# A change to a kernel

A Trainium2 kernel in raw Bass. Each change is traced through the code before it is run; then its result is given, and at the end why.

## The inputs

From the reference program:

~~~python
kernel_name = 'mk_flamingo_gated_d1_seqx_r4_aa39e7'
~~~

The reference program's inputs, by name, type and shape:

~~~text
x: float32 [4, 512, 256]
ctx_1024: float32 [4, 512, 256]
g_xattn: float32 [1]
g_ffn: float32 [1]
L0_ffn_router_w: float32 [8, 256]
L0_ffn_rg: float32 [8, 256, 1024]
L0_ffn_ru: float32 [8, 256, 1024]
L0_ffn_rd: float32 [8, 1024, 256]
L0_ffn_sg: float32 [256, 2048]
L0_ffn_su: float32 [256, 2048]
L0_ffn_sd: float32 [2048, 256]
~~~

## The kernel

This version passes the check below. Parts that the changes do not touch are left out, as marked.

~~~python
from contextlib import ExitStack
import concourse.bass as bass
from concourse import mybir
ALU = mybir.AluOpType
ACT = mybir.ActivationFunctionType
F32 = mybir.dt.float32
F16 = mybir.dt.float16
I32 = mybir.dt.int32
AX_X = mybir.AxisListType.X
P = 128
BIG = 1e30
BIG_ROW = 1000.0
LN_EPS = 1e-5
RMS_EPS = 1.1920928955078125e-07
CAPACITY_FACTOR = 1.25
Y_SCALE = 64.0
W_SCALE = 256.0
A_SCALE = 16.0
LAG = 2
WARM_UP = 32
def flamingo_dtw_moe(nc, x, folded, g_xattn, g_ffn, router_w, rg, ru, rd, sg, su, sd, out, stop=None):
    B, SEQ, H = x.shape
    E, _, IR = rg.shape
    IS = sg.shape[1]
    T = B * SEQ
    W = T // P
    NJ = P // B
    KC = H // P
    NI = SEQ // P
    HALF = SEQ // 2
    NP = NJ // 2
    BW = SEQ // NP
    CW = BW + 1
    SKEW = 2
    S = HALF + SKEW * (NP - 1)
    ROWS = [32, 32, 64, 64, 64]
    RC = max(ROWS)
    NC = len(ROWS)
    ROW_0 = [sum(ROWS[:m]) for m in range(NC)]
    PER_BANK = [P * 2 // n for n in ROWS]
    PARTS = [(m, q) for m in range(NC) for q in range(BW // PER_BANK[m])]
    PARTS_TO = [sum(m <= c for m, _ in PARTS) for c in range(NC)]
    WQ = 4
    NW = BW // WQ
    CAP = int(CAPACITY_FACTOR * T / E)
    NG = 4
    WG = W // NG
    GT = WG * P
    NO_SLOT = 4 * E * CAP
    IC, IC_E = IS // P, IR // P
    TILES_E = [(m, min(P, CAP - m)) for m in range(0, CAP, P)]
    EX_STORES = 16 * 3
    ORDER = [1, 2, 0, 3]
    JOBS = [("shared", g) for g in ORDER[:2]] + [("expert", e) for e in range(E)] + [("shared", g) for g in ORDER[2:]]
    CHUNKS = [(n, kind, i, c) for n, (kind, i) in enumerate(JOBS) for c in range(IC if kind == "shared" else IC_E)]
    NCH = len(CHUNKS)
    FIRST_CHUNK = [next(q for q, ch in enumerate(CHUNKS) if ch[0] == n) for n in range(len(JOBS))] + [NCH]
    PIECE = 1024
    PIECES = 3 * KC * IR // PIECE
    split_at = {}
    for e in range(E):
# ... lines 62 to 65 left out
    LATE_TURN = 2
    ROUTER_FROM = 4
    BASE_AT = ROUTER_FROM + 5
    router_stages = {ROUTER_FROM: (0,), ROUTER_FROM + 1: (1,), ROUTER_FROM + 2: (2,), ROUTER_FROM + 3: (3, 4),
                     BASE_AT: (5,), BASE_AT + 1: (6, 7), BASE_AT + 2: (8,)}
    OUT_SCALE = 1.0 / (A_SCALE * W_SCALE)
    assert [n for _, n in TILES_E] == [P, P, P // 2]
    assert NJ == 32 and H == 2 * P and SEQ == 4 * P and W == 16
    with ExitStack() as stack:
        def sb(name, shape, dt=F32):
            return stack.enter_context(nc.sbuf_tensor(name, shape, dt))
        def sem(name):
            return stack.enter_context(nc.semaphore(name))
        bank = [stack.enter_context(nc.psum_tensor(f"bank{i}", [P, 512], F32)) for i in range(8)]
        X = sb("x_rows", [P, W, H])
        region_a = sb("region_a", [P, 3 * KC * T])
        region_c = sb("region_c", [P, W * H])
        region_d = sb("region_d", [P, BW * (S + 2) // 2])
        region_e = sb("region_e", [P, (S + 2) * CW])
        region_f = sb("region_f", [P, (S + 1) * CW])
# ... lines 86 to 92 left out
        table = region_e[:, :].rearrange("p (s c) -> p s c", c=CW)
        cost = region_f[:, :].rearrange("p (s c) -> p s c", c=CW)
        halves = BW * S // 2
        is_left = region_d[:, 0:halves].bitcast(F16).rearrange("p (w s) -> p w s", w=BW)
        no_up = region_e[:, 0:halves].bitcast(F16).rearrange("p (w s) -> p w s", w=BW)
        leave = region_f[:, 0:halves].bitcast(F16).rearrange("p (w s) -> p w s", w=BW)
        leave_b = region_f[:, halves:2 * halves].bitcast(F16).rearrange("p (w s) -> p w s", w=BW)
        entered = region_e[:, halves:halves + BW * HALF // 2].bitcast(F16).rearrange("p (w i) -> p w i", w=BW)
        left = region_e[:, 0:BW * HALF // 2].bitcast(F16).rearrange("p (w i) -> p w i", w=BW)
        pathT = region_d[:, 0:W * SEQ // 2].bitcast(F16).rearrange("p (n w b j) -> p n w b j", n=NI, w=W, b=B)
# ... lines 103 to 117 left out
        slots = nc.dram_tensor("slots", (E * CAP, 2 * H), F16).ap()
        ex_rows = nc.dram_tensor("ex_rows", (E * CAP, H), F32).ap()
        exT = sb("exT", [P, 2, 2 * KC, CAP], F16)
# ... lines 121 to 145 left out
        ctx_norm = sb("ctx_norm", [P, HALF])
        raw = sb("raw", [P, 2, PIECE])
        picked = raw[:, 0, :].rearrange("p (r d n) -> p r d n", r=2, d=2)
        end_pick = raw[:, 1, 0:NP * BW].rearrange("p (s w) -> p s w", w=BW)
        ends = raw[:, 1, NP * BW:NP * BW + 8 * CW].rearrange("p (n w) -> p n w", w=CW)
        ln_norm = sb("ln_norm", [P, 2, W])
        lane_norm = sb("lane_norm", [P, BW])
        sq_dump = sb("sq_dump", [P, 2, H])
# ... lines 154 to 168 left out
        at_pos = sb("at_pos", [P, NP])
# ... lines 170 to 197 left out
        min_done = sem("min_done")
        scan_done = sem("scan_done")
# ... lines 200 to 219 left out
        prod_ready = sem("prod_ready")
        picked_done = sem("picked_done")
        summed = sem("summed")
        clamped = sem("clamped")
        skewed = [sem(f"skewed{m}") for m in range(NC)]
        raw_loaded = [sem(f"raw_loaded{i}") for i in range(2)]
        masks_done = sem("masks_done")
        offers_done = sem("offers_done")
        offers_ready = sem("offers_ready")
        forced_done = sem("forced_done")
        leave_parts = sem("leave_parts")
        leave_done = sem("leave_done")
        on_path_done = sem("on_path_done")
        raw_hi_done = sem("raw_hi_done")
        raw_scaled = sem("raw_scaled")
        raw_lo_done = sem("raw_lo_done")
        router_loaded = sem("router_loaded")
        zeros_set = sem("zeros_set")
        slots_zeroed = sem("slots_zeroed")
# ... lines 239 to 278 left out
            def __init__(self, semaphore):
                self.semaphore, self.n = semaphore, 0
            def link(self, eng, instruction):
                self.n += 1
                instruction.then_inc(self.semaphore, 1)
                eng.wait_ge(self.semaphore, self.n)
            def mark(self, instruction):
                self.n += 1
                instruction.then_inc(self.semaphore, 1)
                return self.n
        def store_expert(sp, e):
            full = sum(n == P for _, n in TILES_E)
            r = e * CAP
            sp.wait_ge(ex_out_moved, 2 * (e + 1))
            sp.dma_start(ex_rows[r:r + full * P, :].rearrange("(m p) h -> p m h", p=P),
                         ex_out[:, e % 2, 0:full, :]).then_inc(ex_stored, 16)
            m, n = TILES_E[full]
            for c in range(2):
                sp.dma_start(ex_rows[r + m:r + m + n, c * P:(c + 1) * P],
                             ex_out[c * n:(c + 1) * n, e % 2, full, 0:P]).then_inc(ex_stored, 16)
        def raw_piece(n):
            m, r = divmod(n, 4)
            if m == 2:
                return sd[4 * r * P:4 * (r + 1) * P, :].rearrange("(i p) h -> p i h", p=P)
            k, half = divmod(r, 2)
            return (sg, su)[m][k * P:(k + 1) * P, half * PIECE:(half + 1) * PIECE]
        def split_piece(n, z):
            m, r = divmod(n, 4)
            if m == 2:
                return down16[:, z, 4 * r:4 * (r + 1), :].rearrange("p i h -> p (i h)")
            k, half = divmod(r, 2)
            return gu16[:, m, z, k, half * PIECE:(half + 1) * PIECE]
        def group_of_bank(n):
            g, c = divmod(n, 2)
            return NW - 1 - g, c
        PAIRS = [g * WG // 2 + c for g in ORDER for c in range(WG // 2)]
        GROUPS_FOR = [NW - 1] * (W // 4) + [NW] * (W // 4)
        def half(t, h):
            return t.rearrange("p (g w) -> p g w", g=NG)[:, slice(1, 3) if h == 0 else slice(0, NG, NG - 1), :]
        @block.sync
        def _(sp):
            sp.dma_start(X[:, :, :], x.rearrange("b (l w) h -> (b l) w h", w=W)).then_inc(x_loaded, 16)
            sp.dma_start(ctx_rows, folded.rearrange("b d (c p) h -> p (b d c) h", p=P)).then_inc(ctx_loaded, 16)
            for n, g in enumerate((g_xattn, g_ffn)):
                sp.dma_start(gates[:, n:n + 1], g.partition_broadcast(P)).then_inc(small_loaded, 16)
            for k in range(KC):
                sp.dma_start(rw[:, k, :], router_w[:, k * P:(k + 1) * P].rearrange("e p -> p e"),
                             allow_slow_non_contiguous=True).then_inc(router_loaded, 16)
            for m in range(NC):
                sp.wait_ge(dist_done, PARTS_TO[m])
                if m == 0:
                    sp.wait_ge(pads_set, 3)
                    sp.wait_ge(border_set, 1)
                for j in range(NP):
                    r = 2 + ROW_0[m] + SKEW * j
                    sp.dma_start(table[j:P:NP, r:r + ROWS[m], :], dist[j:P:NP, m % 2, 0:ROWS[m], :]).then_inc(skewed[m], 16)
            sp.wait_ge(dist_done, len(PARTS))
            for n in range(12):
                if n >= 2:
                    sp.wait_ge(raw_lo_done, n - 1)
                sp.dma_start(raw[:, n % 2, :] if n < 8 else raw[:, n % 2, :].rearrange("p (i h) -> p i h", h=H),
                             raw_piece(n)).then_inc(raw_loaded[n % 2], 16)
            sp.wait_ge(zeros_set, 1)
            for n in range(E * CAP // P):
                sp.dma_start(slots[n * P:(n + 1) * P, :], end_pick[:, :, :].rearrange(
                    "p s w -> p (s w)")[:, 0:H].bitcast(F16)).then_inc(slots_zeroed, 16)
            def load_expert(u):
                e, m = divmod(u, 3)
                src = (rg[e], ru[e], rd[e])[m].rearrange("(k p) i -> p k i", p=P)
                sp.dma_start(ex_raw[u % 2].rearrange("p (k i) -> p k i", k=src.shape[1]), src).then_inc(ex_raw_loaded[u % 2], 16)
            sp.wait_ge(pathT_ready, 2 * NW)
            load_expert(0)
            sp.wait_ge(x2_done, W // 2)
            load_expert(1)
            tiles_full = sum(n == P for _, n in TILES_E)
            sp.wait_ge(ex_lo_done, KC)
            load_expert(2)
            sp.wait_ge(scattered, 16 * 2 * W)
            for e in range(E):
                if e:
                    sp.wait_ge(exT_ready, 2 * e)
                r = e * CAP
                sp.dma_start(ex_in[:, 0:tiles_full, :, :], slots[r:r + tiles_full * P, :].rearrange(
                    "(m p) (z h) -> p m z h", p=P, z=2)).then_inc(ex_in_loaded, 16)
                for m, n in TILES_E[tiles_full:]:
                    sp.dma_start(ex_in[0:n, m // P, :, :], slots[r + m:r + m + n, :].rearrange(
                        "p (z h) -> p z h", z=2)).then_inc(ex_in_loaded, 16)
                for u in range(max(3 * e + 2, 3), min(3 * e + 5, 3 * E)):
                    sp.wait_ge(ex_lo_done, (u - 1) * KC)
                    load_expert(u)
                if e:
                    store_expert(sp, e - 1)
            store_expert(sp, E - 1)
            outs = out.rearrange("b (l w) h -> (b l) w h", w=W)
            for k, g in enumerate(ORDER):
                sp.wait_ge(shared_added, 2 * (k + 1))
                sp.wait_ge(routed_added, 2 * WG * (k + 1))
                sp.dma_start(outs[:, g * WG:(g + 1) * WG, :], X[:, g * WG:(g + 1) * WG, :]).then_inc(stored, 16)
            sp.wait_ge(stored, 16 * NG)
        @block.gpsimd
        def _(pool):
            pool.memset(ident[:, :], 0.0).then_inc(consts, 1)
            pool.memset(ident16[:, :], 0.0).then_inc(consts, 1)
            pool.memset(ones[:, :], 1.0).then_inc(consts, 1)
            pool.memset(ln_eps[:, :], LN_EPS).then_inc(consts, 1)
# ... lines 384 to 386 left out
            pool.wait_ge(consts, 6)
            pool.tensor_scalar(iota_less[:, :], iota[:, :], 0.5, None, ALU.subtract).then_inc(consts, 1)
            for m in (ident, ident16):
                pool.affine_select(out=m[:, :], in_=m[:, :], compare_op=ALU.not_equal, fill=1.0,
# ... lines 391 to 402 left out
            pool.wait_ge(lane_norm_ready, 1)
            pool.memset(region_e[:, 0:(SKEW * (NP - 1) + 2) * CW], 0.0).then_inc(pads_set, 1)
            pool.memset(region_e[:, (HALF + 2) * CW:(S + 2) * CW], 0.0).then_inc(pads_set, 1)
            pool.wait_ge(pads_set, 2)
            pool.memset(table[:, 0, 0:1], BIG).then_inc(pads_set, 1)
            pool.wait_ge(norm_ready, 1)
            pool.memset(cost[:, 0, 1:CW], BIG).then_inc(top_set, 1)
            pool.wait_ge(lane_norm_done, 1)
            pool.wait_ge(ctx_norm_done, 2)
            n_sum = 0
            for n, (m, q) in enumerate(PARTS):
                V, R = PER_BANK[m], ROWS[m]
# ... lines 415 to 421 left out
                        pool.wait_ge(summed, n_sum)
                    pool.tensor_tensor(total, total, part, ALU.add).then_inc(summed, 1)
                    n_sum += 1
            for n in range(12):
                pool.wait_ge(raw_scaled, n + 1)
                pool.tensor_tensor(split_piece(n, 1), raw[:, n % 2, :], split_piece(n, 0), ALU.subtract).then_inc(raw_lo_done, 1)
            pool.memset(earlier[:, :], 1.0).then_inc(consts, 1)
            pool.memset(rms_eps[:, :], RMS_EPS).then_inc(consts, 1)
            pool.memset(goes_on[:, :, :], 1.0).then_inc(consts, 1)
# ... lines 431 to 435 left out
            pool.memset(goes_on[:, :, 0:1], 0.0).then_inc(consts, 1)
            pool.affine_select(out=earlier[:, :], in_=earlier[:, :], compare_op=ALU.is_gt, fill=0.0,
                               base=0, pattern=[[1, P]], channel_multiplier=-1).then_inc(consts, 1)
            pool.wait_ge(masks_done, 2)
            for w in range(BW):
                pool.tensor_tensor(leave[:, w, :], is_left[:, w, :], iota[:, :], ALU.mult).then_inc(leave_parts, 1)
                pool.tensor_tensor(leave_b[:, w, :], no_up[:, w, :], iota_less[:, :], ALU.mult).then_inc(leave_parts, 1)
            pool.wait_ge(leave_done, 1)
            pool.memset(end_pick[:, :, :], 0.0).then_inc(zeros_set, 1)
            for b in range(B):
                pool.wait_ge(ctx_hi_done, b + 1)
                s = slice(b * NI, (b + 1) * NI)
                pool.tensor_tensor(ctx16[:, 1, s, :], ctx_rows[:, s, :], ctx16[:, 0, s, :],
                                   ALU.subtract).then_inc(ctx_lo_done, 1)
            pool.wait_ge(slots_zeroed, 16 * (E * CAP // P))
            pool.wait_ge(y_lo_done, NG)
            pool.wait_ge(y_hi_done, NG)
            pool.wait_ge(to_slot_done, 1)
# ... lines 454 to 468 left out
        def _(act):
            def move_yT(n):
                act.wait_ge(yT_ready, 2 * n + 1)
                act.activation(yT[:, ORDER[n], 0, :, :], bank[6][:, :].bitcast(F16).rearrange("p (k n) -> p k n", k=KC),
                               ACT.Copy).then_inc(yT_moved_act, 1)
            def move_pathT(g):
                for n in (2 * g, 2 * g + 1):
                    q, c = group_of_bank(n)
                    f, v = divmod(WQ * q, W)
                    src = bank[n % 4][:, :].rearrange("p (w b l) -> p w b l", w=WQ, b=B)
                    act.wait_ge(pathT_ready, n + 1)
                    act.activation(pathT[:, c, v:v + WQ, :, f:NJ:2], src[:, :, :, 0:NP], ACT.Copy).then_inc(pathT_moved, 1)
                    act.activation(pathT[:, 2 + c, W - WQ - v:W - v, :, 1 - f:NJ:2], src[:, ::-1, :, NJ - 1:NP - 1:-1],
                                   ACT.Copy).then_inc(pathT_moved, 1)
            def move_ctxT(n):
                b, k = divmod(n, KC)
                act.wait_ge(ctxT_ready, n + 1)
                act.activation(ctxT[:, k, b * SEQ:(b + 1) * SEQ], bank[n % 4][:, :], ACT.Copy).then_inc(ctxT_moved, 1)
            act.wait_ge(consts, 4)
            act.wait_ge(bn_done, 1)
# ... lines 489 to 491 left out
            for n in range(KC * W // 4):
                q, k = divmod(n, KC)
                act.wait_ge(lnT_ready, n + 1)
                for f in range(2):
                    w = W * f + 4 * q
                    act.activation(lnT[:, k, w:w + 4, :, 0:NP],
                                   bank[4 + n % 4][:, :].rearrange("p (w b j f) -> p f w b j", w=4, b=B, f=2)[:, f],
                                   ACT.Copy, scale=-2.0).then_inc(lnT_moved_act, 1)
            act.wait_ge(ln1_done, W)
            for w in range(W):
# ... lines 502 to 506 left out
            for n in range(len(PARTS) + 1):
                if n < len(PARTS):
                    V = PER_BANK[PARTS[n][0]]
                    act.wait_ge(prod_ready, n + 1)
                    if n >= 2:
                        act.wait_ge(clamped, n - 1)
                        act.wait_ge(dist_done, n - 1)
                    for d, mine in enumerate((chain0, chain1)):
                        act.activation(picked[:, n % 2, d, :].rearrange("p (w i) -> p w i", w=V),
                                       bank[1 + n % 3][:, :].rearrange("p (w d i) -> p d w i", w=V, d=2)[:, d],
                                       ACT.Copy, scale=mine).then_inc(picked_done, 1)
                if n:
                    r = n - 1
                    m, q = PARTS[r]
                    V = PER_BANK[m]
# ... lines 522 to 524 left out
                    if q == 0 and m >= 2:
                        act.wait_ge(skewed[m - 2], 16 * NP)
                    act.activation(dist[:, m % 2, 0:ROWS[m], 1 + V * q:1 + V * (q + 1)].rearrange("p i w -> p w i"),
                                   picked[:, r % 2, 0, :].rearrange("p (w i) -> p w i", w=V), ACT.Sqrt).then_inc(dist_done, 1)
            for n in range(12):
                act.wait_ge(raw_loaded[n % 2], 16 * (n // 2 + 1))
                act.activation(split_piece(n, 0), raw[:, n % 2, :], ACT.Copy, scale=W_SCALE).then_inc(raw_hi_done, 1)
                act.activation(raw[:, n % 2, :], raw[:, n % 2, :], ACT.Copy, scale=W_SCALE).then_inc(raw_scaled, 1)
            act.wait_ge(router_loaded, 16 * KC)
            act.activation(rw16[:, 0, :, :], rw[:, :, :], ACT.Copy, scale=W_SCALE).then_inc(rw_hi_done, 1)
            act.wait_ge(small_loaded, 32)
            act.activation(tanhs[:, :], gates[:, :], ACT.Tanh).then_inc(tanh_done, 1)
            act.wait_ge(leave_done, 1)
            for b in range(B):
                s = slice(b * NI, (b + 1) * NI)
                act.activation(ctx16[:, 0, s, :], ctx_rows[:, s, :], ACT.Copy).then_inc(ctx_hi_done, 1)
            for g in range(NW):
                move_pathT(g)
            for h in range(2):
                if h:
                    for n in range(2):
                        move_yT(n)
                act.wait_ge(bn2_done, h + 1)
                act.activation(half(rstd[:, 0, :], h), half(mv[:, :, 1], h), ACT.Sqrt, bias=ln_eps[:, 0:1]).then_inc(std2_done, 1)
                for n in (2 * h, 2 * h + 1):
                    s = slice(ORDER[n] * WG, (ORDER[n] + 1) * WG)
                    act.wait_ge(yn_done, (n + 1) * WG)
                    act.activation(y16[:, s, 0, :], yn[:, s, :], ACT.Copy).then_inc(y_hi_done, 1)
            act.wait_ge(msq_done, 1)
            act.activation(msq[:, 1, :], msq[:, 0, :], ACT.Sqrt, scale=1.0 / Y_SCALE ** 2, bias=rms_eps[:, 0:1]).then_inc(rms_done, 1)
            for q in range(NCH + 1):
                if q < NCH:
# ... lines 557 to 561 left out
                    act.activation(gated[q % 2][:, 0:cols], bank[q % 2][:, 0:cols], ACT.Silu,
                                   scale=1.0 / (Y_SCALE * W_SCALE)).then_inc(silu_done, 1)
                if q >= 1:
                    r = q - 1
                    cols = GT if CHUNKS[r][1] == "shared" else CAP
                    act.wait_ge(gated_done, q)
                    if r >= 4:
                        act.wait_ge(down_done, r - 3)
                    act.activation(act16[:, r % 4, 0, 0:cols], act32[r % 2][:, 0:cols], ACT.Copy).then_inc(act_hi_done, 1)
                if q == LATE_TURN:
                    for n in range(2, NG):
                        move_yT(n)
                if q == ROUTER_FROM:
                    act.wait_ge(shifted, 1)
                    act.activation(probs[:, :, :], probs[:, :, :], ACT.Exp).then_inc(exp_done, 1)
                for e, j in split_at.get(q, ()):
# ... lines 578 to 584 left out
                    act.activation(ex_gu[e % 2][:, 0, j * PIECE:(j + 1) * PIECE],
                                   ex_raw[m % 2][:, k * PIECE:(k + 1) * PIECE], ACT.Copy,
                                   scale=W_SCALE).then_inc(ex_hi_done, 1)
                if q in turn_at:
                    e = turn_at[q]
                    act.wait_ge(exT_ready, 2 * e + 1)
                    act.activation(exT[:, e % 2, 0:KC, :], bank[6][:, :].bitcast(F16)[:, 0:KC * CAP].rearrange(
                        "p (k n) -> p k n", k=KC), ACT.Copy).then_inc(exT_moved_act, 1)
                job = next((n for n in range(len(JOBS)) if FIRST_CHUNK[n + 1] + LAG - 1 == q), None)
                if job is not None and JOBS[job][0] == "expert":
# ... lines 595 to 598 left out
                    act.activation(ex_out[:, e % 2, 0:2, :], bank[4][:, :].rearrange("p (m h) -> p m h", m=2),
                                   ACT.Copy).then_inc(ex_out_moved, 1)
                    act.activation(ex_out[:, e % 2, 2, 0:P], bank[5][:, 0:P], ACT.Copy).then_inc(ex_out_moved, 1)
        @block.vector
        def _(dve):
            step = Count(dve_step)
            def link(instruction):
                step.link(dve, instruction)
# ... lines 607 to 623 left out
            nc.vector.tensor_scalar(dist[:, :, :, 0].rearrange("p m i -> p (m i)"), iota[:, 0:2 * RC], 0.0, border,
                                    ALU.is_ge, ALU.mult).then_inc(border_set, 1)
            dve.wait_ge(x_loaded, 16)
            for w in range(W):
# ... lines 628 to 635 left out
            for w in range(W):
                nc.vector.tensor_scalar(ln1[:, w, :], X[:, w, :], mv[:, w, 0:1], rstd[:, 1, w:w + 1],
                                        ALU.subtract, ALU.mult).then_inc(ln1_done, 1)
            link(nc.vector.memset(spread, 0.0))
            for f in range(2):
# ... lines 641 to 656 left out
            dve.wait_ge(norm_ready, 1)
            nc.vector.tensor_scalar(ctx_norm[:, :], bank[0][:, 0:HALF], chain0, None, ALU.mult).then_inc(ctx_norm_done, 1)
            dve.wait_ge(ctx_norm_done, 1)
            nc.vector.scalar_tensor_tensor(out=ctx_norm[:, :], in0=bank[0][:, HALF:SEQ], scalar=chain1,
                                           in1=ctx_norm[:, :], op0=ALU.mult, op1=ALU.add).then_inc(ctx_norm_done, 1)
            dve.wait_ge(lane_norm_ready, 1)
            nc.vector.tensor_copy(lane_norm[:, :], bank[4][:, 0:BW]).then_inc(lane_norm_done, 1)
            link(nc.vector.tensor_scalar(cost[:, 0, 0:1], border, -1.0, BIG, ALU.mult, ALU.add))
            dve.wait_ge(top_set, 1)
            to_next = [l - (l % NP > 0) for l in range(NJ)]
            for s in range(S):
                if s in ROW_0:
                    dve.wait_ge(skewed[ROW_0.index(s)], 16 * NP)
                if s:
                    dve.wait_ge(scan_done, s)
                nc.vector.tensor_tensor(table[:, s, 1:CW], cost[:, s, 1:CW], cost[:, s, 0:BW],
                                        ALU.min).then_inc(min_done, 1)
                dve.wait_ge(min_done, s + 1)
                if s:
                    dve.wait_ge(shift_done, s)
                nc.vector.tensor_tensor_scan(out=cost[:, s + 1, :], data0=table[:, s, :], data1=table[:, s + 2, :],
                                             initial=BIG, op0=ALU.min, op1=ALU.add).then_inc(scan_done, 1)
                nc.vector.stream_shuffle(table[:, s + 1, 0:1], cost[:, s, BW:CW], to_next).then_inc(shift_done, 1)
            dve.wait_ge(scan_done, S)
            dve.wait_ge(shift_done, S)
            dve.wait_ge(skewed[NC - 1], 16 * NP)
            at_left = cost[:, 1:S + 1, 0:BW].rearrange("p s w -> p w s")
            at_diag = cost[:, 0:S, 0:BW].rearrange("p s w -> p w s")
            at_up = cost[:, 0:S, 1:CW].rearrange("p s w -> p w s")
            least = table[:, 0:S, 1:CW].rearrange("p s w -> p w s")
            nc.vector.tensor_tensor(is_left, at_left, least, ALU.is_lt).then_inc(masks_done, 1)
            dve.wait_ge(raw_lo_done, 12)
            link(nc.vector.tensor_tensor(end_pick[:, :, :], cost[:, HALF:HALF + SKEW * (NP - 1) + 1:SKEW, 1:CW],
                                         at_pos[:, :].unsqueeze(2).broadcast_to((P, NP, BW)), ALU.mult))
            dve.wait_ge(masks_done, 1)
            nc.vector.tensor_tensor(no_up, at_up, at_diag, ALU.is_ge).then_inc(masks_done, 1)
            last_meet = step.mark(nc.vector.tensor_reduce(ends[:, 0, 0:BW], end_pick[:, :, :].rearrange("p s w -> p w s"),
                                                          AX_X, ALU.add))
            beside = [NJ - 1 - l if l < NP else l for l in range(NJ)]
# ... lines 696 to 758 left out
            def keep_last(w):
                return step.mark(v.tensor_copy(last_back[:, w, :], back[:, (w + 1) % 2, HALF:HALF + SKEW * (NP - 1) + 1:SKEW]))
            step.mark(v.memset(back[:, :, 0:1], 0.0))
            link(v.tensor_copy(back[:, 0, 1:S + 1], iota[:, :]))
            dve.wait_ge(masks_done, 2)
            for w in range(BW):
                a = w % 2
                step.mark(v.tensor_tensor(pick[:, 0, :], no_up[:, w, :], back[:, a, 0:S], ALU.mult))
# ... lines 767 to 804 left out
            v.tensor_tensor(forced, outside[:, 0, :].unsqueeze(2).broadcast_to((P, BW, NP)),
                            at_last[:, :].unsqueeze(1).broadcast_to((P, BW, NP)), ALU.mult).then_inc(forced_done, 1)
            dve.wait_ge(leave_parts, 2 * BW)
            link(v.tensor_tensor(leave, leave, leave_b, ALU.max))
            dve.wait_ge(forced_done, 1)
            last_cells = leave[:, :, HALF - 1:S:SKEW]
            v.tensor_tensor(last_cells, last_cells, forced, ALU.max).then_inc(leave_done, 1)
            dve.wait_ge(leave_done, 1)
            def mark_left(w):
                v.tensor_scalar(left[:, w, :], iota_row[:, :], left_after[:, w:w + 1], None, ALU.is_lt).then_inc(on_path_done, 1)
            def after_group(w):
                return step.mark(v.tensor_tensor(left_after[:, w:w + WQ], leave_at[:, w:w + WQ], outside[:, 1, w:w + WQ], ALU.add))
# ... lines 817 to 833 left out
            nc.vector.scalar_tensor_tensor(out=rw16[:, 1, :, :], in0=rw[:, :, :], scalar=W_SCALE,
                                           in1=rw16[:, 0, :, :], op0=ALU.mult, op1=ALU.subtract).then_inc(rw_lo_done, 1)
            def normalise(h):
                dve.wait_ge(std2_done, h + 1)
# ... lines 838 to 842 left out
                for n in (2 * h, 2 * h + 1):
                    for w in range(ORDER[n] * WG, (ORDER[n] + 1) * WG):
                        nc.vector.tensor_scalar(yn[:, w, :], X[:, w, :], mv[:, w, 0:1], rstd[:, 1, w:w + 1],
                                                ALU.subtract, ALU.mult).then_inc(yn_done, 1)
                if h:
                    link(nc.vector.tensor_tensor(msq[:, 0, :], mv[:, :, 1], rstd[:, 1, :], ALU.mult))
                    nc.vector.tensor_tensor(msq[:, 0, :], msq[:, 0, :], rstd[:, 1, :], ALU.mult).then_inc(msq_done, 1)
            def low_half(n):
                s = slice(ORDER[n] * WG, (ORDER[n] + 1) * WG)
                dve.wait_ge(y_hi_done, n + 1)
                dve.wait_ge(yn_done, (n + 1) * WG)
                nc.vector.tensor_tensor(y16[:, s, 1, :], yn[:, s, :], y16[:, s, 0, :], ALU.subtract).then_inc(y_lo_done, 1)
            def move_yT(n):
                dve.wait_ge(yT_ready, 2 * n + 2)
                nc.vector.tensor_copy(yT[:, ORDER[n], 1, :, :], bank[7][:, :].bitcast(F16).rearrange("p (k n) -> p k n", k=KC))\
                    .then_inc(yT_moved_dve, 1)
# ... lines 859 to 885 left out
            def over_e(row):
                return row.unsqueeze(1).broadcast_to(all_e)
# ... lines 888 to 949 left out
            def add_routed(n):
                w = ORDER[n // WG] * WG + n % WG
                for k in range(2):
                    dve.wait_ge(gathered[ORDER[n // WG]], 16 * 2 * WG)
                    if k:
                        dve.wait_ge(routed_added, 2 * n + 1)
                    nc.vector.scalar_tensor_tensor(out=X[:, w, :], in0=gathered_rows[:, w, k, :],
                                                   scalar=per_tok[:, 3 + k, w:w + 1], in1=X[:, w, :],
                                                   op0=ALU.mult, op1=ALU.add).then_inc(routed_added, 1)
            def add_shared(g):
                for h in range(2):
                    w = g * WG + 2 * h
                    nc.vector.scalar_tensor_tensor(out=X[:, w:w + 2, :], in0=bank[4 + h][:, :].rearrange(
                        "p (w h) -> p w h", w=2), scalar=out_gate[:, 0:1], in1=X[:, w:w + 2, :],
                        op0=ALU.mult, op1=ALU.add).then_inc(shared_added, 1)
# ... lines 965 to 1009 left out
        def _(pe):
            def warm_up(products):
                for _ in range(products):
                    pe.matmul(bank[7][:, 0:P], ident[:, :], ident[:, :], start=True, stop=True)
# ... lines 1014 to 1043 left out
            def lane_norms():
                pe.wait_ge(spread_done, 2)
                pe.wait_ge(ln_norm_turned, 1)
                for f in range(2):
                    o = bank[4][:, W * f:W * (f + 1)]
                    pe.matmul(o, spread[:, 0, f, :], ln_norm[:, 0, :], start=True, stop=False)
                    last = pe.matmul(o, spread[:, 1, f, :], ln_norm[:, 1, :], start=False, stop=True)
                last.then_inc(lane_norm_ready, 1)
            for n, (m, q) in enumerate(PARTS):
                V, R = PER_BANK[m], ROWS[m]
# ... lines 1054 to 1068 left out
            def turn_path(g):
                for n in (2 * g, 2 * g + 1):
                    q, c = group_of_bank(n)
                    pe.wait_ge(on_path_done, min(2 * WQ * (g + 1) + WQ, 2 * BW))
                    if n >= 4:
                        pe.wait_ge(pathT_moved, 2 * (n - 3))
                    for v in range(WQ):
                        o = bank[n % 4][:, v * P:(v + 1) * P]
                        rows = slice(c * P, (c + 1) * P)
                        pe.matmul(o, entered[:, WQ * q + v, rows], ident16[:, :], start=True, stop=False)
                        last = pe.matmul(o, left[:, WQ * q + v, rows], minus_ident16[:, :], start=False, stop=True)
                    last.then_inc(pathT_ready, 1)
# ... lines 1081 to 1104 left out
            def turn_y(n):
                pe.wait_ge(y_hi_done, n + 1)
                pe.wait_ge(y_lo_done, n + 1)
                pe.wait_ge(x2_done, W // 2)
                for z in range(2):
                    if n:
                        pe.wait_ge((yT_moved_act, yT_moved_dve)[z], n)
                    for k in range(KC):
                        for c in range(WG):
                            last = pe.transpose(bank[6 + z][:, :].bitcast(F16)[:, (k * WG + c) * P:(k * WG + c + 1) * P],
                                                y16[:, ORDER[n] * WG + c, z, k * P:(k + 1) * P], ident16[:, :])
                    last.then_inc(yT_ready, 1)
# ... lines 1117 to 1119 left out
            def logits():
                pe.wait_ge(yT_moved_act, NG)
                pe.wait_ge(yT_moved_dve, NG)
                pe.wait_ge(rw_lo_done, 1)
                for w in range(W):
                    g, c = divmod(w, WG)
                    for n, (k, (zy, zw)) in enumerate((k, p) for k in range(KC) for p in pairs):
                        last = pe.matmul(bank[7][:, w * E:(w + 1) * E], yT[:, g, zy, k, c * P:(c + 1) * P], rw16[:, zw, k, :],
                                         start=(n == 0), stop=(n == 3 * KC - 1))
                last.then_inc(logits_ready, 1)
# ... lines 1130 to 1146 left out
            def down(q):
                n, kind, i, c = CHUNKS[q]
                tiles = [(m * P, P) for m in range(WG)] if kind == "shared" else TILES_E
                for t, (m, rows) in enumerate(tiles):
                    for za, zw in pairs:
                        weights = down16[:, zw, c, :] if kind == "shared" else \
                            ex_gu[i % 2][:, zw, 2 * KC * IR + c * H:2 * KC * IR + (c + 1) * H]
                        first = c == 0 and t % 2 == 0 and (za, zw) == pairs[0]
                        final = q + 1 == FIRST_CHUNK[n + 1] and (za, zw) == pairs[-1]
                        if rows == P:
                            last = pe.matmul(bank[4 + t // 2][:, (t % 2) * H:(t % 2 + 1) * H],
                                             act16[:, q % 4, za, m:m + rows], weights,
                                             start=first, stop=final, skip_group_check=True)
                            continue
                        for h in range(2):
                            last = pe.matmul(bank[4 + t // 2][h * rows:(h + 1) * rows, 0:P],
                                             act16[:, q % 4, za, m:m + rows], weights[:, h * P:(h + 1) * P],
                                             start=first, stop=final, skip_group_check=True)
                last.then_inc(down_done, 1)
            for q in range(NCH + LAG):
                if q < NCH:
                    n, kind, i, c = CHUNKS[q]
                    if kind == "shared" and q == 0:
                        pe.wait_ge(raw_lo_done, 12)
                        pe.wait_ge(yT_moved_act, 2)
                        pe.wait_ge(yT_moved_dve, 2)
                    if kind == "expert" and c == 0:
# ... lines 1174 to 1180 left out
                if q >= LAG:
# ... lines 1182 to 1187 left out
                            pe.wait_ge(shared_added, 2 * sum(k == "shared" for k, _ in JOBS[:n]))
                        else:
                            pe.wait_ge(ex_out_moved, 2 * (JOBS[n - 1][1] + 1))
                    pe.wait_ge(act_lo_done, r + 1)
                    down(r)
                if q == LATE_TURN:
                    for n in range(2, NG):
# ... lines 1195 to 1213 left out
_INS = ["x", "folded", "g_xattn", "g_ffn", "L0_ffn_router_w", "L0_ffn_rg", "L0_ffn_ru", "L0_ffn_rd",
        "L0_ffn_sg", "L0_ffn_su", "L0_ffn_sd"]
_OUTS = [((4, 512, 256), "float32")]
def kernel(**inputs):
# ... lines 1218 to 1224 left out
    inputs = dict(inputs, folded=_np.stack([ctx[:, :half], ctx[:, :half - 1:-1]], axis=1))
    arrays, args = {}, []
    for name in _INS:
        a = _np.ascontiguousarray(inputs[name])
        arrays[f"in_{name}_dram"] = a
        args.append(nc.dram_tensor(f"in_{name}_dram", a.shape, _mybir.dt.from_np(a.dtype), kind="ExternalInput").ap())
    for i, (shape, dtype) in enumerate(_OUTS):
        dt = _mybir.dt.from_np(_np.dtype(dtype))
        args.append(nc.dram_tensor(f"out_{i}_dram", shape, dt, kind="ExternalOutput").ap())
# ... lines 1234 to 1237 left out
~~~

## The check

Each version is built for the chip and then run in the instruction-level simulator with its race detector on. The run must end, and the outputs must be finite and agree with the reference within bounds. A version can fail by a data race, a semaphore race, a deadlock, NaN or inf, wrong values, a read of memory that it has not written, or a refusal by the build. The simulator fills memory that was never written with NaN and refuses most reads of bytes that still belong to an earlier tile. The race detector takes semaphore waits and drains, with what follows from them, as order. Queue order serves between TensorE's matmuls and transposes, except in the row-tile case below; on another engine it does not order a compute instruction's write after an earlier compute instruction's read, whatever the distance. It also counts as data races, when nothing orders them, two engines on one PSUM bank and 32-partition quadrant, reads included; two matmuls from different row tiles of one tiling mode into one bank and quadrant; and two Pool instructions in which different Q7 cores both read or both write the same 16 partitions, the cores being counted from each operand's start partition. A wait on an engine's compute instruction covers its earlier compute instructions. Most reads of SBUF or PSUM bytes last written under another tensor's name are refused, padding included.

## Change 1, to the kernel above

~~~diff
--- before.py
+++ after.py
@@ -55,6 +55,9 @@
     CHUNKS = [(n, kind, i, c) for n, (kind, i) in enumerate(JOBS) for c in range(IC if kind == "shared" else IC_E)]
     NCH = len(CHUNKS)
     FIRST_CHUNK = [next(q for q, ch in enumerate(CHUNKS) if ch[0] == n) for n in range(len(JOBS))] + [NCH]
+    POOL_ROWS, MASK_ROWS = 220, 20
+    SPLIT_EARLY, SPLIT_BEFORE, SPLIT_AFTER = range(0, 6), range(6, 8), range(8, 10)
+    split_beside = {1: 10, 2: 11}
     PIECE = 1024
     PIECES = 3 * KC * IR // PIECE
     split_at = {}
@@ -94,9 +97,9 @@
         cost = region_f[:, :].rearrange("p (s c) -> p s c", c=CW)
         halves = BW * S // 2
         is_left = region_d[:, 0:halves].bitcast(F16).rearrange("p (w s) -> p w s", w=BW)
-        no_up = region_e[:, 0:halves].bitcast(F16).rearrange("p (w s) -> p w s", w=BW)
+        no_up = region_a[:, 3 * KC * T - halves:3 * KC * T].bitcast(F16).rearrange("p (w s) -> p w s", w=BW)
         leave = region_f[:, 0:halves].bitcast(F16).rearrange("p (w s) -> p w s", w=BW)
-        leave_b = region_f[:, halves:2 * halves].bitcast(F16).rearrange("p (w s) -> p w s", w=BW)
+        leave_b = region_e[:, 0:halves].bitcast(F16).rearrange("p (w s) -> p w s", w=BW)
         entered = region_e[:, halves:halves + BW * HALF // 2].bitcast(F16).rearrange("p (w i) -> p w i", w=BW)
         left = region_e[:, 0:BW * HALF // 2].bitcast(F16).rearrange("p (w i) -> p w i", w=BW)
         pathT = region_d[:, 0:W * SEQ // 2].bitcast(F16).rearrange("p (n w b j) -> p n w b j", n=NI, w=W, b=B)
@@ -146,8 +149,10 @@
         ctx_norm = sb("ctx_norm", [P, HALF])
         raw = sb("raw", [P, 2, PIECE])
         picked = raw[:, 0, :].rearrange("p (r d n) -> p r d n", r=2, d=2)
-        end_pick = raw[:, 1, 0:NP * BW].rearrange("p (s w) -> p s w", w=BW)
-        ends = raw[:, 1, NP * BW:NP * BW + 8 * CW].rearrange("p (n w) -> p n w", w=CW)
+        exT32 = exT[:, :, :, :].rearrange("p a k n -> p (a k n)").bitcast(F32)
+        end_pick = exT32[:, 0:NP * BW].rearrange("p (s w) -> p s w", w=BW)
+        ends = exT32[:, NP * BW:NP * BW + 8 * CW].rearrange("p (n w) -> p n w", w=CW)
+        zeros = exT32[:, 1280 - H:1280]
         ln_norm = sb("ln_norm", [P, 2, W])
         lane_norm = sb("lane_norm", [P, BW])
         sq_dump = sb("sq_dump", [P, 2, H])
@@ -224,6 +229,8 @@
         skewed = [sem(f"skewed{m}") for m in range(NC)]
         raw_loaded = [sem(f"raw_loaded{i}") for i in range(2)]
         masks_done = sem("masks_done")
+        masks_rest = sem("masks_rest")
+        ends_picked = sem("ends_picked")
         offers_done = sem("offers_done")
         offers_ready = sem("offers_ready")
         forced_done = sem("forced_done")
@@ -308,6 +315,12 @@
                 return down16[:, z, 4 * r:4 * (r + 1), :].rearrange("p i h -> p (i h)")
             k, half = divmod(r, 2)
             return gu16[:, m, z, k, half * PIECE:(half + 1) * PIECE]
+        def masks_of(s, to):
+            at_left = cost[:, s + 1:to + 1, 0:BW].rearrange("p s w -> p w s")
+            at_diag = cost[:, s:to, 0:BW].rearrange("p s w -> p w s")
+            at_up = cost[:, s:to, 1:CW].rearrange("p s w -> p w s")
+            least = table[:, s:to, 1:CW].rearrange("p s w -> p w s")
+            return ((is_left[:, :, s:to], at_left, least, ALU.is_lt), (no_up[:, :, s:to], at_up, at_diag, ALU.is_ge))
         def group_of_bank(n):
             g, c = divmod(n, 2)
             return NW - 1 - g, c
@@ -333,15 +346,18 @@
                     r = 2 + ROW_0[m] + SKEW * j
                     sp.dma_start(table[j:P:NP, r:r + ROWS[m], :], dist[j:P:NP, m % 2, 0:ROWS[m], :]).then_inc(skewed[m], 16)
             sp.wait_ge(dist_done, len(PARTS))
-            for n in range(12):
+            def load_piece(n):
                 if n >= 2:
                     sp.wait_ge(raw_lo_done, n - 1)
                 sp.dma_start(raw[:, n % 2, :] if n < 8 else raw[:, n % 2, :].rearrange("p (i h) -> p i h", h=H),
                              raw_piece(n)).then_inc(raw_loaded[n % 2], 16)
+            for n in SPLIT_EARLY:
+                load_piece(n)
             sp.wait_ge(zeros_set, 1)
             for n in range(E * CAP // P):
-                sp.dma_start(slots[n * P:(n + 1) * P, :], end_pick[:, :, :].rearrange(
-                    "p s w -> p (s w)")[:, 0:H].bitcast(F16)).then_inc(slots_zeroed, 16)
+                sp.dma_start(slots[n * P:(n + 1) * P, :], zeros.bitcast(F16)).then_inc(slots_zeroed, 16)
+            for n in range(len(SPLIT_EARLY), 12):
+                load_piece(n)
             def load_expert(u):
                 e, m = divmod(u, 3)
                 src = (rg[e], ru[e], rd[e])[m].rearrange("(k p) i -> p k i", p=P)
@@ -377,6 +393,7 @@
             sp.wait_ge(stored, 16 * NG)
         @block.gpsimd
         def _(pool):
+            pool.memset(zeros, 0.0).then_inc(zeros_set, 1)
             pool.memset(ident[:, :], 0.0).then_inc(consts, 1)
             pool.memset(ident16[:, :], 0.0).then_inc(consts, 1)
             pool.memset(ones[:, :], 1.0).then_inc(consts, 1)
@@ -422,9 +439,11 @@
                         pool.wait_ge(summed, n_sum)
                     pool.tensor_tensor(total, total, part, ALU.add).then_inc(summed, 1)
                     n_sum += 1
-            for n in range(12):
-                pool.wait_ge(raw_scaled, n + 1)
-                pool.tensor_tensor(split_piece(n, 1), raw[:, n % 2, :], split_piece(n, 0), ALU.subtract).then_inc(raw_lo_done, 1)
+            def low_halves(pieces):
+                for n in pieces:
+                    pool.wait_ge(raw_scaled, n + 1)
+                    pool.tensor_tensor(split_piece(n, 1), raw[:, n % 2, :], split_piece(n, 0), ALU.subtract).then_inc(raw_lo_done, 1)
+            low_halves(SPLIT_EARLY)
             pool.memset(earlier[:, :], 1.0).then_inc(consts, 1)
             pool.memset(rms_eps[:, :], RMS_EPS).then_inc(consts, 1)
             pool.memset(goes_on[:, :, :], 1.0).then_inc(consts, 1)
@@ -436,17 +455,25 @@
             pool.memset(goes_on[:, :, 0:1], 0.0).then_inc(consts, 1)
             pool.affine_select(out=earlier[:, :], in_=earlier[:, :], compare_op=ALU.is_gt, fill=0.0,
                                base=0, pattern=[[1, P]], channel_multiplier=-1).then_inc(consts, 1)
-            pool.wait_ge(masks_done, 2)
+            pool.wait_ge(skewed[NC - 1], 16 * NP)
+            pool.wait_ge(prod_ready, len(PARTS))
+            for s in range(0, POOL_ROWS, MASK_ROWS):
+                pool.wait_ge(scan_done, s + MASK_ROWS)
+                pool.wait_ge(min_done, s + MASK_ROWS)
+                for mask, a, b, op in masks_of(s, s + MASK_ROWS):
+                    pool.tensor_tensor(mask, a, b, op).then_inc(masks_done, 1)
+            pool.wait_ge(masks_done, 2 * POOL_ROWS // MASK_ROWS)
+            pool.wait_ge(masks_rest, 2)
+            pool.wait_ge(ends_picked, 1)
             for w in range(BW):
                 pool.tensor_tensor(leave[:, w, :], is_left[:, w, :], iota[:, :], ALU.mult).then_inc(leave_parts, 1)
                 pool.tensor_tensor(leave_b[:, w, :], no_up[:, w, :], iota_less[:, :], ALU.mult).then_inc(leave_parts, 1)
-            pool.wait_ge(leave_done, 1)
-            pool.memset(end_pick[:, :, :], 0.0).then_inc(zeros_set, 1)
             for b in range(B):
                 pool.wait_ge(ctx_hi_done, b + 1)
                 s = slice(b * NI, (b + 1) * NI)
                 pool.tensor_tensor(ctx16[:, 1, s, :], ctx_rows[:, s, :], ctx16[:, 0, s, :],
                                    ALU.subtract).then_inc(ctx_lo_done, 1)
+            low_halves(range(len(SPLIT_EARLY), 12))
             pool.wait_ge(slots_zeroed, 16 * (E * CAP // P))
             pool.wait_ge(y_lo_done, NG)
             pool.wait_ge(y_hi_done, NG)
@@ -526,20 +553,28 @@
                         act.wait_ge(skewed[m - 2], 16 * NP)
                     act.activation(dist[:, m % 2, 0:ROWS[m], 1 + V * q:1 + V * (q + 1)].rearrange("p i w -> p w i"),
                                    picked[:, r % 2, 0, :].rearrange("p (w i) -> p w i", w=V), ACT.Sqrt).then_inc(dist_done, 1)
-            for n in range(12):
-                act.wait_ge(raw_loaded[n % 2], 16 * (n // 2 + 1))
-                act.activation(split_piece(n, 0), raw[:, n % 2, :], ACT.Copy, scale=W_SCALE).then_inc(raw_hi_done, 1)
-                act.activation(raw[:, n % 2, :], raw[:, n % 2, :], ACT.Copy, scale=W_SCALE).then_inc(raw_scaled, 1)
+            def high_halves(pieces):
+                for n in pieces:
+                    act.wait_ge(raw_loaded[n % 2], 16 * (n // 2 + 1))
+                    act.activation(split_piece(n, 0), raw[:, n % 2, :], ACT.Copy, scale=W_SCALE).then_inc(raw_hi_done, 1)
+                    act.wait_ge(raw_hi_done, n + 1)
+                    act.activation(raw[:, n % 2, :], raw[:, n % 2, :], ACT.Copy, scale=W_SCALE).then_inc(raw_scaled, 1)
+            high_halves(SPLIT_EARLY)
             act.wait_ge(router_loaded, 16 * KC)
             act.activation(rw16[:, 0, :, :], rw[:, :, :], ACT.Copy, scale=W_SCALE).then_inc(rw_hi_done, 1)
             act.wait_ge(small_loaded, 32)
             act.activation(tanhs[:, :], gates[:, :], ACT.Tanh).then_inc(tanh_done, 1)
-            act.wait_ge(leave_done, 1)
+            act.wait_ge(masks_done, 2 * POOL_ROWS // MASK_ROWS)
+            act.wait_ge(masks_rest, 2)
+            act.wait_ge(ends_picked, 1)
             for b in range(B):
                 s = slice(b * NI, (b + 1) * NI)
                 act.activation(ctx16[:, 0, s, :], ctx_rows[:, s, :], ACT.Copy).then_inc(ctx_hi_done, 1)
+            act.wait_ge(leave_done, 1)
+            high_halves(SPLIT_BEFORE)
             for g in range(NW):
                 move_pathT(g)
+            high_halves(SPLIT_AFTER)
             for h in range(2):
                 if h:
                     for n in range(2):
@@ -568,6 +603,8 @@
                     if r >= 4:
                         act.wait_ge(down_done, r - 3)
                     act.activation(act16[:, r % 4, 0, 0:cols], act32[r % 2][:, 0:cols], ACT.Copy).then_inc(act_hi_done, 1)
+                if q in split_beside:
+                    high_halves((split_beside[q],))
                 if q == LATE_TURN:
                     for n in range(2, NG):
                         move_yT(n)
@@ -679,17 +716,13 @@
                 nc.vector.stream_shuffle(table[:, s + 1, 0:1], cost[:, s, BW:CW], to_next).then_inc(shift_done, 1)
             dve.wait_ge(scan_done, S)
             dve.wait_ge(shift_done, S)
+            nc.vector.tensor_tensor(end_pick[:, :, :], cost[:, HALF:HALF + SKEW * (NP - 1) + 1:SKEW, 1:CW],
+                                    at_pos[:, :].unsqueeze(2).broadcast_to((P, NP, BW)), ALU.mult).then_inc(ends_picked, 1)
             dve.wait_ge(skewed[NC - 1], 16 * NP)
-            at_left = cost[:, 1:S + 1, 0:BW].rearrange("p s w -> p w s")
-            at_diag = cost[:, 0:S, 0:BW].rearrange("p s w -> p w s")
-            at_up = cost[:, 0:S, 1:CW].rearrange("p s w -> p w s")
-            least = table[:, 0:S, 1:CW].rearrange("p s w -> p w s")
-            nc.vector.tensor_tensor(is_left, at_left, least, ALU.is_lt).then_inc(masks_done, 1)
-            dve.wait_ge(raw_lo_done, 12)
-            link(nc.vector.tensor_tensor(end_pick[:, :, :], cost[:, HALF:HALF + SKEW * (NP - 1) + 1:SKEW, 1:CW],
-                                         at_pos[:, :].unsqueeze(2).broadcast_to((P, NP, BW)), ALU.mult))
-            dve.wait_ge(masks_done, 1)
-            nc.vector.tensor_tensor(no_up, at_up, at_diag, ALU.is_ge).then_inc(masks_done, 1)
+            dve.wait_ge(prod_ready, len(PARTS))
+            for mask, a, b, op in masks_of(POOL_ROWS, S):
+                nc.vector.tensor_tensor(mask, a, b, op).then_inc(masks_rest, 1)
+            dve.wait_ge(ends_picked, 1)
             last_meet = step.mark(nc.vector.tensor_reduce(ends[:, 0, 0:BW], end_pick[:, :, :].rearrange("p s w -> p w s"),
                                                           AX_X, ALU.add))
             beside = [NJ - 1 - l if l < NP else l for l in range(NJ)]
@@ -760,7 +793,8 @@
                 return step.mark(v.tensor_copy(last_back[:, w, :], back[:, (w + 1) % 2, HALF:HALF + SKEW * (NP - 1) + 1:SKEW]))
             step.mark(v.memset(back[:, :, 0:1], 0.0))
             link(v.tensor_copy(back[:, 0, 1:S + 1], iota[:, :]))
-            dve.wait_ge(masks_done, 2)
+            dve.wait_ge(masks_rest, 2)
+            dve.wait_ge(masks_done, 2 * POOL_ROWS // MASK_ROWS)
             for w in range(BW):
                 a = w % 2
                 step.mark(v.tensor_tensor(pick[:, 0, :], no_up[:, w, :], back[:, a, 0:S], ALU.mult))
@@ -1167,7 +1201,7 @@
                 if q < NCH:
                     n, kind, i, c = CHUNKS[q]
                     if kind == "shared" and q == 0:
-                        pe.wait_ge(raw_lo_done, 12)
+                        pe.wait_ge(raw_lo_done, 8)
                         pe.wait_ge(yT_moved_act, 2)
                         pe.wait_ge(yT_moved_dve, 2)
                     if kind == "expert" and c == 0:
@@ -1188,6 +1222,8 @@
                             pe.wait_ge(shared_added, 2 * sum(k == "shared" for k, _ in JOBS[:n]))
                         else:
                             pe.wait_ge(ex_out_moved, 2 * (JOBS[n - 1][1] + 1))
+                    if n == 0 and c % 4 == 0:
+                        pe.wait_ge(raw_lo_done, 9 + c // 4)
                     pe.wait_ge(act_lo_done, r + 1)
                     down(r)
                 if q == LATE_TURN:
~~~

### Trace

1. The hunks in order.
 - New constants: POOL_ROWS 220, MASK_ROWS 20, split ranges 0..5, 6..7, 8..9, and pieces 10 and 11 beside chunks 1 and 2.
 - `no_up` moves to the tail of `region_a`; `leave_b` moves to `region_e`.
 - `end_pick`, `ends` and a new `zeros` become float views of `exT`.
 - New semaphores `masks_rest` and `ends_picked`; new helper `masks_of`.
 - SP: pieces 0..5, then the zero stores to `slots`, then pieces 6..11.
 - Pool: `zeros` memset first, low halves in two batches, mask rows 0..219 during the scan, new waits before `leave`.
 - Activation: high halves in batches, with an added `raw_hi_done` wait; the ctx16 waits change.
 - Vector: `end_pick` comes earlier, mask rows 220..285, and the `raw_lo_done` 12 wait goes.
 - PE: waits for 8 pieces, then 9 + c//4 before down products.

2. Sizes. B=4, SEQ=512, H=256, NP=16, BW=32, CW=33, S=256+30=286. The tiles 128,128,64 give CAP=320 and E=8. halves = 32*286/2 = 4576 floats. `region_a` has 3*2*2048 = 12288, so `no_up` is floats 7712..12287. `exT` is 2*4*320 = 2560 fp16 = 1280 floats: `end_pick` 0..511, `ends` 512..775, `zeros` 1024..1279. These are disjoint and in bounds. The views keep the tensor name `exT`. No new tensor is allocated.

3. Do the mask rows read finished data? Pool at s=0 waits `scan_done` 20 and `min_done` 20. `at_left` reads cost rows 1..20, and row 20 is written by scan 19, increment 20. `least` reads table rows 0..19, columns 1.., from mins 0..19. At s=100 both counts are 120, rows to 120. The last trip, s=200, waits 220 and reads cost row 220, from scan 219. The shuffle writes only column 0 of table, which `least` does not read. Later scans write cost rows above. The waits close the reads.

4. Are the mask writes of the two engines disjoint? Pool writes columns 0..219 of each row of 286, Vector 220..285; fp16 offset 440 bytes. No byte is shared. Pool makes 11 trips with 2 increments each, 22, equal to `2 * POOL_ROWS // MASK_ROWS`. Every `masks_done` wait is for 22 and every `masks_rest` wait for 2, one incrementing engine each. No semaphore ambiguity arises.

5. Is `region_a` free for `no_up`? The definitions of `gu16`, `down16`, `lnT` and `ctxT` are left out. By size `gu16` is 2*2*2*2048 fp16 = 8192 floats and `down16` 4096, together exactly 12288. If laid in that order, `no_up` touches only piece 7's low half (7680..8191) and the down pieces 8..11. Piece 5's low half ends at 7168. Early pieces stay clear. Pieces 6 and up are converted after `act.wait_ge(leave_done, 1)`, and Pool follows through `raw_scaled`. `leave_done` follows the Vector backtrace reads and `leave_parts` 64, so the printed `no_up` readers are finished. Earlier product readers are closed by `prod_ready` 32 on both mask writers.

6. Is `region_d` free for Pool's `is_left` at s=0? Where `dist` lives is left out; 2*64*33 = 4224 floats would fit in `region_d` (4608). Pool waits `skewed[NC - 1]`, set 4, whose issue on SP follows `dist_done` 32. It does not wait `skewed[3]`, which reads `dist` slot 1. Vector waits `skewed[3]` only at s=128, so `scan_done` 20 does not carry it. The Trainium skill's DMA page says completion is not FIFO per issuing engine. If `dist` were a view of `region_d`, that would be a possible race with set 3. The printed lines do not establish the alias, so this stays an open risk rather than a finding.

7. `region_e` and `region_f`. Pool writes `leave` and `leave_b` after `masks_done` 22, `masks_rest` 2 and `ends_picked` 1. Vector's mask and `end_pick` reads of cost and table are complete then; the scans and shuffles stand before them under `scan_done` S and `shift_done` S. `leave_b` ends at 4576, where `entered` begins. `left` overlaps it, but is written after the `leave_done` wait, which follows the max. No conflict appears.

8. ctx16 is now written before `leave_done`. Its placement is left out. Two planes of 16x256 fp16 are 4096 floats, and the freed upper part of `region_f` (4576..9470) holds that. The three new Activation waits retire cost and table. That fits such a placement.

9. `exT`. `zeros` is written once by Pool at the start, read by 20 stores after `zeros_set` 1. Pool waits `slots_zeroed` 320 before scattering; SP waits `scattered` before loading `ex_in`; the first `exT` write waits `exT_ready`. The overwrite is therefore ordered after the stores. The meeting work on `ends` precedes `leave_done`, also upstream. `end_pick` is read after `ends_picked` 1.

10. Is there a deadlock over the pieces? Load 6 waits `raw_lo_done` 5 and load 7 waits 6, both from the early batch. Activation converts 6 and 7 after `leave_done`; Pool lowers them after ctx, which needs `ctx_hi_done` issued earlier by Activation. Load 8 waits 7, load 9 waits 8; Activation takes 8 and 9 after moving pathT, which waits PE and Vector. Load 10 waits 9, load 11 waits 10. Piece 10 is converted at q=1, piece 11 at q=2.

11. Can Activation reach q=2 while Pool is held in the low halves? It needs gate products 0..2, `gated_done` 2 and `act_hi`. Gate products need 8 pieces. `to_slot_done` comes from router stages at q=4..10, so the passing Pool program was already stuck before scattering through those chunks; work on chunks 0..2 cannot depend on what Pool does after it. PE's down for c=0 waits 9, with piece 8 converted before the chunk loop; c=4, 8, 12 wait 10, 11, 12 for pieces 9, 10, 11, which hold chunks 4.., 8.., 12... SP reaches `load_expert(0)` once piece 9 is lowered. No cycle is found.

12. The `c` and `n` in the new PE wait come from left-out lines. With n compared to `JOBS[n - 1]` just above, they belong to the chunk being lowered, r. Under that reading the wait matches `down16[:, zw, c, :]`.

13. `raw` reuse: `end_pick` and `ends` no longer lie there, so removing Vector's wait for 12 exposes nothing printed. The added `raw_hi_done` wait before in-place scaling counts n+1 across batches run in order 0..11, consistent. Operand legality: Pool compares SBUF operands only, fp32 in, fp16 out, within `tensor_tensor`; no PSUM operand is added there.

14. Weighing. Counts, row bounds, buffer lives and the cross-engine chain all close. The riskiest new access is Pool's early `is_left` write in `region_d`, guarded by `pool.wait_ge(skewed[NC - 1], 16 * NP)`, with set 3 not named. It closes if `dist` is separate or that DMA is otherwise ordered. No certain fault is established; the forecast is a pass, with a data race as the main alternative.

Verdict before the run: it passes the check (chance of passing: 66 in 100).

### Result

The version was refused by the build.

~~~text
AssertionError: tensor_tensor on nc.gpsimd: is_lt with in0 dt.float32, in1 dt.float32 and out dt.float16 has no Pool-engine datapath: with a floating-point out the Pool engine runs only pow, or add, subtract and mult on floating-point inputs (neuron-cc: NCC_IBIR766 "the Pool engine only supports pow/add/subtract/mult for float TensorTensor", or NCC_IXCG966 / NCC_IXCG083 when in0 is a 32- or 64-bit integer); use nc.vector.tensor_tensor
  line 1270, in kernel: flamingo_dtw_moe(nc, *args)
  line 394, in flamingo_dtw_moe: @block.gpsimd
  line 464, in _: pool.tensor_tensor(mask, a, b, op).then_inc(masks_done, 1)
~~~

## Trying a fix

The build refuses `pool.tensor_tensor(mask, a, b, op)`, line 464: `is_lt` with float32 `in0` and `in1` and a float16 out has no Pool datapath. As the message puts it, a Pool `tensor_tensor` with a floating-point out runs only pow, or add, subtract and mult on floating-point inputs. `masks_of` returns `ALU.is_lt` for `is_left` and `ALU.is_ge` for `no_up`; the new Pool loop issues both for rows 0 to 219, so the second would be refused too. The same comparisons were on Vector before the change. A repair has to issue them there for all S = 286 rows, with waits that no longer expect 22 Pool increments. Arithmetic on Pool would need scratch and a further step to give 0 or 1. Vector's two increments can serve `masks_done` again, leaving the moved buffers and split pieces as changed.

~~~diff
--- before.py
+++ after.py
@@ -56,5 +56,4 @@
     NCH = len(CHUNKS)
     FIRST_CHUNK = [next(q for q, ch in enumerate(CHUNKS) if ch[0] == n) for n in range(len(JOBS))] + [NCH]
-    POOL_ROWS, MASK_ROWS = 220, 20
     SPLIT_EARLY, SPLIT_BEFORE, SPLIT_AFTER = range(0, 6), range(6, 8), range(8, 10)
     split_beside = {1: 10, 2: 11}
@@ -230,5 +229,4 @@
         raw_loaded = [sem(f"raw_loaded{i}") for i in range(2)]
         masks_done = sem("masks_done")
-        masks_rest = sem("masks_rest")
         ends_picked = sem("ends_picked")
         offers_done = sem("offers_done")
@@ -456,13 +454,5 @@
             pool.affine_select(out=earlier[:, :], in_=earlier[:, :], compare_op=ALU.is_gt, fill=0.0,
                                base=0, pattern=[[1, P]], channel_multiplier=-1).then_inc(consts, 1)
-            pool.wait_ge(skewed[NC - 1], 16 * NP)
-            pool.wait_ge(prod_ready, len(PARTS))
-            for s in range(0, POOL_ROWS, MASK_ROWS):
-                pool.wait_ge(scan_done, s + MASK_ROWS)
-                pool.wait_ge(min_done, s + MASK_ROWS)
-                for mask, a, b, op in masks_of(s, s + MASK_ROWS):
-                    pool.tensor_tensor(mask, a, b, op).then_inc(masks_done, 1)
-            pool.wait_ge(masks_done, 2 * POOL_ROWS // MASK_ROWS)
-            pool.wait_ge(masks_rest, 2)
+            pool.wait_ge(masks_done, 2)
             pool.wait_ge(ends_picked, 1)
             for w in range(BW):
@@ -565,6 +555,5 @@
             act.wait_ge(small_loaded, 32)
             act.activation(tanhs[:, :], gates[:, :], ACT.Tanh).then_inc(tanh_done, 1)
-            act.wait_ge(masks_done, 2 * POOL_ROWS // MASK_ROWS)
-            act.wait_ge(masks_rest, 2)
+            act.wait_ge(masks_done, 2)
             act.wait_ge(ends_picked, 1)
             for b in range(B):
@@ -721,6 +710,6 @@
             dve.wait_ge(skewed[NC - 1], 16 * NP)
             dve.wait_ge(prod_ready, len(PARTS))
-            for mask, a, b, op in masks_of(POOL_ROWS, S):
-                nc.vector.tensor_tensor(mask, a, b, op).then_inc(masks_rest, 1)
+            for mask, a, b, op in masks_of(0, S):
+                nc.vector.tensor_tensor(mask, a, b, op).then_inc(masks_done, 1)
             dve.wait_ge(ends_picked, 1)
             last_meet = step.mark(nc.vector.tensor_reduce(ends[:, 0, 0:BW], end_pick[:, :, :].rearrange("p s w -> p w s"),
@@ -794,6 +783,5 @@
             step.mark(v.memset(back[:, :, 0:1], 0.0))
             link(v.tensor_copy(back[:, 0, 1:S + 1], iota[:, :]))
-            dve.wait_ge(masks_rest, 2)
-            dve.wait_ge(masks_done, 2 * POOL_ROWS // MASK_ROWS)
+            dve.wait_ge(masks_done, 2)
             for w in range(BW):
                 a = w % 2
~~~

No comparison is left on Pool among the printed lines. Vector issues two mask instructions after `scan_done` S, every `skewed` set and `prod_ready`; all three consumers wait for `masks_done` 2. This also removes the early `is_left` write whose order against set 3 was open. The refusal stopped the build before any simulation, so a hidden race remains possible: `ctx16`, `no_up` and the split buffers rest on left-out placements. That keeps the chance moderate despite the closed counts. Chance of passing: 72 in 100.

The patched version passed the check.

The run confirms that the build accepts the mask comparisons on Vector and that the check finds no further fault in the patched version; the patched version was not run on a chip. The patch cures the fault, and no other printed Pool line holds a `tensor_tensor` comparison. Comparisons do remain on Pool in the printed `pool.affine_select` lines, with `ALU.not_equal` and `ALU.is_gt`; the build accepts those. It gives up the mask work on Pool beside the scan: all 286 rows now wait for the scan's end. The buffer moves and split pieces stay, and no run tested any hunk alone.

## Why change 1 failed

The rule that decides the case comes from the build's message: a Pool `tensor_tensor` with a floating-point out has a datapath only for `pow`, or for add, subtract and mult on floating-point inputs. `masks_of` gave Pool comparisons instead. In the passing kernel both comparisons stood on `nc.vector.tensor_tensor`, and the Pool `tensor_tensor` operations printed there are add, subtract and mult, which the rule allows.

On a chip. The build refuses this version, so no program exists and nothing reaches a chip.

The trace in hindsight. Step 13 went wrong: "Operand legality: Pool compares SBUF operands only, fp32 in, fp16 out, within `tensor_tensor`". It checked memory and noted the dtypes, then took the operation as legal without asking whether Pool supports it. Steps 3, 4 and 6 followed these Pool instructions for order and overlap, and none asked whether they could be built.

The open risk in step 6, an early `is_left` write in `region_d` without a wait on `skewed[3]`, was not run, because the build stopped first. The patched version has no Pool write of `is_left`: Vector writes it after the scan, when it has waited for every `skewed` set. Its pass therefore does not settle that risk. The numbers in steps 2 to 5 that can be recounted from printed lines hold.

To carry over. When a change moves a `tensor_tensor` from Vector to Pool, check the ALU operation together with the input and output dtypes. By this message a floating-point output of a Pool `tensor_tensor` allows only `pow`, or add, subtract and mult on floating-point inputs, so comparisons such as `is_lt` are refused there.
